# A hand-synchronised single-core kernel for the whole block: fused norms, grouped Mamba scan, output projection and a dense top-2 MoE

A Trainium2 kernel in raw Bass, reviewed for correctness before it was run.

## The reference

~~~python
import numpy as np
import jax
import jax.numpy as jnp
def _softmax(x, axis=-1):
    return jax.nn.softmax(x, axis=axis)
def _gelu(x):
    return jax.nn.gelu(x, approximate=True)
def _silu(x):
    return jax.nn.silu(x)
def _sigmoid(x):
    return jax.nn.sigmoid(x)
def _layernorm(x, axis=-1, eps=1e-05):
    m = jnp.mean(x, axis=axis, keepdims=True)
    v = jnp.var(x, axis=axis, keepdims=True)
    return (x - m) / jnp.sqrt(v + eps)
def _scatter_add(tgt, idx, src, axis=0):
    return tgt.at[idx].add(src)
def _segment_sum(src, seg, n):
    return jax.ops.segment_sum(src, seg, n)
kernel_name = 'mk_metaformer_d1_conv_nchw512_r4_ecfa96'
def setup_inputs(seed: int=0):
    np.random.seed(seed)
    _w = jnp.asarray
    def _rec_inputs():
        import jax
        import jax.numpy as jnp
        _gk = jax.random.key(seed)
        x = 7.22e-05 + 1 * jax.random.normal(jax.random.fold_in(_gk, 1), (4, 128, 16, 16), jnp.float32)
        return x
    x = _rec_inputs()
    def _L0_conv_setup():
        import jax, jax.numpy as jnp
        from jax import lax
        import numpy as np
        INPUT_DIM = 128
        OUTPUT_DIM = 128
        D_STATE = 16
        D_CONV = 4
        EXPAND = 2
        D_MODEL = INPUT_DIM // 4
        D_INNER = EXPAND * D_MODEL
        DT_RANK = (D_MODEL + 15) // 16
        EPS = 1e-05
        def layer_norm(x, g, b):
            mu = jnp.mean(x, axis=-1, keepdims=True)
            var = jnp.mean((x - mu) ** 2, axis=-1, keepdims=True)
            return (x - mu) * lax.rsqrt(var + EPS) * g + b
        def mamba(x, in_proj_w, conv_w, conv_b, x_proj_w, dt_proj_w, dt_proj_b, A_log, D_param, out_proj_w):
            Beff, L, _ = x.shape
            xz = jnp.einsum('bld,ed->ble', x, in_proj_w)
            xi, z = jnp.split(xz, 2, axis=-1)
            xc = lax.conv_general_dilated(xi.transpose(0, 2, 1), conv_w[:, None, :], (1,), [(D_CONV - 1, 0)], feature_group_count=D_INNER)
            xc = jax.nn.silu(xc + conv_b[None, :, None]).transpose(0, 2, 1)
            dbc = jnp.einsum('bld,ed->ble', xc, x_proj_w)
            dt = dbc[..., :DT_RANK]
            Bs = dbc[..., DT_RANK:DT_RANK + D_STATE]
            Cs = dbc[..., DT_RANK + D_STATE:]
            dt = jax.nn.softplus(jnp.einsum('blr,er->ble', dt, dt_proj_w) + dt_proj_b)
            A = -jnp.exp(A_log)
            def step(h, inp):
                dt_t, B_t, C_t, x_t = inp
                dA = jnp.exp(dt_t[:, :, None] * A)
                h = dA * h + (dt_t * x_t)[:, :, None] * B_t[:, None, :]
                y = jnp.einsum('bds,bs->bd', h, C_t)
                return (h, y)
            h0 = jnp.zeros((Beff, D_INNER, D_STATE), x.dtype)
            _, ys = lax.scan(step, h0, (dt.transpose(1, 0, 2), Bs.transpose(1, 0, 2), Cs.transpose(1, 0, 2), xc.transpose(1, 0, 2)))
            y = ys.transpose(1, 0, 2) + xc * D_param
            y = y * jax.nn.silu(z)
            return jnp.einsum('bld,od->blo', y, out_proj_w)
        key = jax.random.key(seed)
        ks = jax.random.split(key, 10)
        inp = {'x': jax.random.normal(ks[0], (4, INPUT_DIM, 16, 16), jnp.float32), 'norm_g': jnp.ones((INPUT_DIM,), jnp.float32), 'norm_b': jnp.zeros((INPUT_DIM,), jnp.float32), 'in_proj_w': jax.random.normal(ks[1], (2 * D_INNER, D_MODEL), jnp.float32) * 0.02, 'conv_w': jax.random.normal(ks[2], (D_INNER, D_CONV), jnp.float32) * 0.2, 'conv_b': jnp.zeros((D_INNER,), jnp.float32), 'x_proj_w': jax.random.normal(ks[3], (DT_RANK + 2 * D_STATE, D_INNER), jnp.float32) * 0.02, 'dt_proj_w': jax.random.normal(ks[4], (D_INNER, DT_RANK), jnp.float32) * 0.1, 'dt_proj_b': jnp.full((D_INNER,), -2.0, jnp.float32), 'A_log': jnp.log(jnp.broadcast_to(jnp.arange(1, D_STATE + 1, dtype=jnp.float32), (D_INNER, D_STATE))), 'D_param': jnp.ones((D_INNER,), jnp.float32), 'out_proj_w': jax.random.normal(ks[5], (D_MODEL, D_INNER), jnp.float32) * 0.02, 'proj_w': jax.random.normal(ks[6], (OUTPUT_DIM, INPUT_DIM), jnp.float32) * 0.02, 'proj_b': jnp.zeros((OUTPUT_DIM,), jnp.float32), 'skip_scale': jnp.ones((1,), jnp.float32)}
        return inp
    _L0_conv_all = _L0_conv_setup()
    _L0_conv_in = {k: v for k, v in _L0_conv_all.items() if k in ('norm_g', 'norm_b', 'in_proj_w', 'conv_w', 'conv_b', 'x_proj_w', 'dt_proj_w', 'dt_proj_b', 'A_log', 'D_param', 'out_proj_w', 'proj_w', 'proj_b', 'skip_scale')}
    del _L0_conv_all
    def _L0_ffn_setup():
        import jax, jax.numpy as jnp
        import numpy as np
        B, S, H, E, F, TOP_K = (4, 512, 128, 16, 256, 2)
        def _moe_forward(inputs, router_w, gate_w, up_w, down_w):
            b, s, h = inputs.shape
            x = inputs.reshape(-1, h)
            T = x.shape[0]
            router_logits = x @ router_w.T
            top_vals, top_idx = jax.lax.top_k(router_logits, TOP_K)
            weights = jax.nn.softmax(top_vals.astype(jnp.float32), axis=-1)
            combine = jnp.zeros((T, router_w.shape[0]), jnp.float32)
            combine = combine.at[jnp.arange(T)[:, None], top_idx].set(weights)
            def step(acc, ew):
                wg, wu, wd, ce = ew
                hid = jax.nn.silu(x @ wg) * (x @ wu)
                y = hid @ wd
                return (acc + ce[:, None] * y, None)
            out0 = jnp.zeros_like(x)
            out, _ = jax.lax.scan(step, out0, (gate_w, up_w, down_w, combine.T))
            return (out.reshape(b, s, h), router_logits, top_idx)
        key = jax.random.key(seed)
        k0, k1, k2, k3, k4 = jax.random.split(key, 5)
        scale = 0.02
        return {'inputs': jax.random.normal(k0, (B, S, H), dtype=jnp.float32), 'router_w': jax.random.normal(k1, (E, H), dtype=jnp.float32) * scale, 'gate_w': jax.random.normal(k2, (E, H, F), dtype=jnp.float32) * scale, 'up_w': jax.random.normal(k3, (E, H, F), dtype=jnp.float32) * scale, 'down_w': jax.random.normal(k4, (E, F, H), dtype=jnp.float32) * scale}
    _L0_ffn_all = _L0_ffn_setup()
    _L0_ffn_in = {k: v for k, v in _L0_ffn_all.items() if k in ('router_w', 'gate_w', 'up_w', 'down_w')}
    del _L0_ffn_all
    return {'x': x, 'L0_conv_norm_g': _L0_conv_in['norm_g'], 'L0_conv_norm_b': _L0_conv_in['norm_b'], 'L0_conv_in_proj_w': _L0_conv_in['in_proj_w'], 'L0_conv_conv_w': _L0_conv_in['conv_w'], 'L0_conv_conv_b': _L0_conv_in['conv_b'], 'L0_conv_x_proj_w': _L0_conv_in['x_proj_w'], 'L0_conv_dt_proj_w': _L0_conv_in['dt_proj_w'], 'L0_conv_dt_proj_b': _L0_conv_in['dt_proj_b'], 'L0_conv_A_log': _L0_conv_in['A_log'], 'L0_conv_D_param': _L0_conv_in['D_param'], 'L0_conv_out_proj_w': _L0_conv_in['out_proj_w'], 'L0_conv_proj_w': _L0_conv_in['proj_w'], 'L0_conv_proj_b': _L0_conv_in['proj_b'], 'L0_conv_skip_scale': _L0_conv_in['skip_scale'], 'L0_ffn_router_w': _L0_ffn_in['router_w'], 'L0_ffn_gate_w': _L0_ffn_in['gate_w'], 'L0_ffn_up_w': _L0_ffn_in['up_w'], 'L0_ffn_down_w': _L0_ffn_in['down_w']}
def reference(x, L0_conv_norm_g, L0_conv_norm_b, L0_conv_in_proj_w, L0_conv_conv_w, L0_conv_conv_b, L0_conv_x_proj_w, L0_conv_dt_proj_w, L0_conv_dt_proj_b, L0_conv_A_log, L0_conv_D_param, L0_conv_out_proj_w, L0_conv_proj_w, L0_conv_proj_b, L0_conv_skip_scale, L0_ffn_router_w, L0_ffn_gate_w, L0_ffn_up_w, L0_ffn_down_w):
    import jax
    import jax.numpy as jnp
    def _L0_conv_ref(x, norm_g, norm_b, in_proj_w, conv_w, conv_b, x_proj_w, dt_proj_w, dt_proj_b, A_log, D_param, out_proj_w, proj_w, proj_b, skip_scale):
        import jax, jax.numpy as jnp
        from jax import lax
        import numpy as np
        INPUT_DIM = 128
        OUTPUT_DIM = 128
        D_STATE = 16
        D_CONV = 4
        EXPAND = 2
        D_MODEL = INPUT_DIM // 4
        D_INNER = EXPAND * D_MODEL
        DT_RANK = (D_MODEL + 15) // 16
        EPS = 1e-05
        def layer_norm(x, g, b):
            mu = jnp.mean(x, axis=-1, keepdims=True)
            var = jnp.mean((x - mu) ** 2, axis=-1, keepdims=True)
            return (x - mu) * lax.rsqrt(var + EPS) * g + b
        def mamba(x, in_proj_w, conv_w, conv_b, x_proj_w, dt_proj_w, dt_proj_b, A_log, D_param, out_proj_w):
            Beff, L, _ = x.shape
            xz = jnp.einsum('bld,ed->ble', x, in_proj_w)
            xi, z = jnp.split(xz, 2, axis=-1)
            xc = lax.conv_general_dilated(xi.transpose(0, 2, 1), conv_w[:, None, :], (1,), [(D_CONV - 1, 0)], feature_group_count=D_INNER)
            xc = jax.nn.silu(xc + conv_b[None, :, None]).transpose(0, 2, 1)
            dbc = jnp.einsum('bld,ed->ble', xc, x_proj_w)
            dt = dbc[..., :DT_RANK]
            Bs = dbc[..., DT_RANK:DT_RANK + D_STATE]
            Cs = dbc[..., DT_RANK + D_STATE:]
            dt = jax.nn.softplus(jnp.einsum('blr,er->ble', dt, dt_proj_w) + dt_proj_b)
            A = -jnp.exp(A_log)
            def step(h, inp):
                dt_t, B_t, C_t, x_t = inp
                dA = jnp.exp(dt_t[:, :, None] * A)
                h = dA * h + (dt_t * x_t)[:, :, None] * B_t[:, None, :]
                y = jnp.einsum('bds,bs->bd', h, C_t)
                return (h, y)
            h0 = jnp.zeros((Beff, D_INNER, D_STATE), x.dtype)
            _, ys = lax.scan(step, h0, (dt.transpose(1, 0, 2), Bs.transpose(1, 0, 2), Cs.transpose(1, 0, 2), xc.transpose(1, 0, 2)))
            y = ys.transpose(1, 0, 2) + xc * D_param
            y = y * jax.nn.silu(z)
            return jnp.einsum('bld,od->blo', y, out_proj_w)
        B, C, H, W = x.shape
        L = H * W
        xf = x.reshape(B, C, L).transpose(0, 2, 1)
        xn = layer_norm(xf, norm_g, norm_b)
        chunks = xn.reshape(B, L, 4, D_MODEL).transpose(2, 0, 1, 3).reshape(4 * B, L, D_MODEL)
        ym = mamba(chunks, in_proj_w, conv_w, conv_b, x_proj_w, dt_proj_w, dt_proj_b, A_log, D_param, out_proj_w)
        ym = ym + skip_scale * chunks
        y = ym.reshape(4, B, L, D_MODEL).transpose(1, 2, 0, 3).reshape(B, L, C)
        y = layer_norm(y, norm_g, norm_b)
        y = jnp.einsum('blc,oc->blo', y, proj_w) + proj_b
        return y.transpose(0, 2, 1).reshape(B, OUTPUT_DIM, H, W)
    def _L0_ffn_ref(inputs, router_w, gate_w, up_w, down_w):
        import jax, jax.numpy as jnp
        import numpy as np
        B, S, H, E, F, TOP_K = (4, 512, 128, 16, 256, 2)
        def _moe_forward(inputs, router_w, gate_w, up_w, down_w):
            b, s, h = inputs.shape
            x = inputs.reshape(-1, h)
            T = x.shape[0]
            router_logits = x @ router_w.T
            top_vals, top_idx = jax.lax.top_k(router_logits, TOP_K)
            weights = jax.nn.softmax(top_vals.astype(jnp.float32), axis=-1)
            combine = jnp.zeros((T, router_w.shape[0]), jnp.float32)
            combine = combine.at[jnp.arange(T)[:, None], top_idx].set(weights)
            def step(acc, ew):
                wg, wu, wd, ce = ew
                hid = jax.nn.silu(x @ wg) * (x @ wu)
                y = hid @ wd
                return (acc + ce[:, None] * y, None)
            out0 = jnp.zeros_like(x)
            out, _ = jax.lax.scan(step, out0, (gate_w, up_w, down_w, combine.T))
            return (out.reshape(b, s, h), router_logits, top_idx)
        out, router_logits, selected_experts = _moe_forward(inputs, router_w, gate_w, up_w, down_w)
        return out
    def _gn(v, G=32, eps=1e-05):
        B_, C_, H_, W_ = v.shape
        g = v.reshape(B_, G, C_ // G, H_, W_)
        m = jnp.mean(g, axis=(2, 3, 4), keepdims=True)
        s = jnp.var(g, axis=(2, 3, 4), keepdims=True)
        return ((g - m) / jnp.sqrt(s + eps)).reshape(v.shape)
    def _ln_c(v, eps=1e-06):
        m = jnp.mean(v, axis=1, keepdims=True)
        s = jnp.var(v, axis=1, keepdims=True)
        return (v - m) / jnp.sqrt(s + eps)
    def _ln_t(v, eps=1e-05):
        m = jnp.mean(v, axis=-1, keepdims=True)
        s = jnp.var(v, axis=-1, keepdims=True)
        return (v - m) / jnp.sqrt(s + eps)
    def _to_tokens(v):
        B_, C_, H_, W_ = v.shape
        return v.reshape(B_, C_, H_ * W_).transpose(0, 2, 1)
    def _from_tokens(t, like):
        B_, C_, H_, W_ = like.shape
        return t.transpose(0, 2, 1).reshape(B_, C_, H_, W_)
    x = x + _L0_conv_ref(_ln_c(x), L0_conv_norm_g, L0_conv_norm_b, L0_conv_in_proj_w, L0_conv_conv_w, L0_conv_conv_b, L0_conv_x_proj_w, L0_conv_dt_proj_w, L0_conv_dt_proj_b, L0_conv_A_log, L0_conv_D_param, L0_conv_out_proj_w, L0_conv_proj_w, L0_conv_proj_b, L0_conv_skip_scale)
    t = _to_tokens(x)
    t = t + _L0_ffn_ref(_ln_t(t), L0_ffn_router_w, L0_ffn_gate_w, L0_ffn_up_w, L0_ffn_down_w)
    x = _from_tokens(t, x)
    return x
_drawn_inputs = setup_inputs
def setup_inputs(seed=0):
    import zlib
    import numpy as np
    out = dict(_drawn_inputs(seed))
    spreads = {'L0_conv_norm_g': (1.0, 0.2),
     'L0_conv_norm_b': (0.0, 0.1),
     'L0_conv_conv_b': (0.0, 0.8),
     'L0_conv_dt_proj_b': (-2.0, 0.6),
     'L0_conv_D_param': (1.0, 0.6),
     'L0_conv_proj_b': (0.0, 0.1)}
    factors = {'L0_conv_in_proj_w': 8.0,
     'L0_conv_conv_w': 8.0,
     'L0_conv_x_proj_w': 8.0,
     'L0_conv_dt_proj_w': 8.0,
     'L0_conv_A_log': 8.0,
     'L0_conv_out_proj_w': 8.0,
     'L0_ffn_router_w': 8.0,
     'L0_ffn_gate_w': 8.0,
     'L0_ffn_up_w': 8.0,
     'L0_ffn_down_w': 8.0}
    for name, (base, spread) in spreads.items():
        noise = np.random.default_rng([zlib.crc32(name.encode()), seed]).standard_normal(out[name].shape)
        drawn = base * np.exp(spread * noise) if base else spread * noise
        out[name] = jnp.asarray(drawn.astype(out[name].dtype))
    for name, factor in factors.items():
        out[name] = (out[name] * factor).astype(out[name].dtype)
    return out
~~~

## The kernel

A first version; none has passed the check yet.

The kernel keeps channels on partitions and tokens on the free axis, packs two Mamba chunks per 128-partition group, and runs the state recurrence as one `tensor_tensor_scan` per state and batch. B, C and the expert weights are broadcast over partitions by selector matmuls in float32r, with each value split into a rounded part and a remainder to keep fp32 accuracy. Softplus is built from Abs, Exp and a short log1p polynomial, so ScalarE stays in one table set. All five engines are ordered by named semaphores, and the eight PSUM banks are reused from phase to phase.

~~~python
from contextlib import ExitStack
import numpy as np
import concourse.bass as bass
from concourse import mybir
P = 128
BATCH, C, T = 4, 128, 256
CHUNKS, DM, DI = 4, 32, 64
PAIRS = CHUNKS // 2
NS = 16
RANK = 2
TAPS = 4
E, F = 16, 256
FH = F // P
HALVES = 2
N = BATCH * T // HALVES
GROUPS = HALVES * PAIRS
DTK = 2 * RANK + 1
LOG1P = (2.00000001, 0.66666317, 0.40024839, 0.27961494, 0.28174741)
BLK = N // P
EPS_IN, EPS = 1e-6, 1e-5
F32, F32R, U32 = mybir.dt.float32, mybir.dt.float32r, mybir.dt.uint32
ALU, ACT = mybir.AluOpType, mybir.ActivationFunctionType
COLS = {}
_at = 0
for _name, _width in (("norm_g", 1), ("norm_b", 1), ("proj_b", 1), ("skip", 1), ("conv_w", TAPS), ("conv_b", 1),
                      ("D", 1), ("A_log", NS), ("in_x", P), ("in_z", P), ("bc", P), ("dt_in", 2 * RANK),
                      ("dt_out", P), ("out", 2 * DM), ("proj", P), ("router", E)):
    COLS[_name] = (_at, _at + _width)
    _at += _width
NPACK = _at
def build(nc, x, params, gate_w, up_w, down_w, out):
    with ExitStack() as ctx:
        def sb(name, shape, dt=F32):
            return ctx.enter_context(nc.sbuf_tensor(name, shape, dt))
        def sem(name):
            return ctx.enter_context(nc.semaphore(name))
        bank = [ctx.enter_context(nc.psum_tensor(f"bank{i}", [P, N], F32)) for i in range(8)]
        X = sb("X", [P, HALVES, N])
        par = sb("par", [P, NPACK])
        Wg = sb("Wg", [P, E, F])
        Wu = sb("Wu", [P, E, F])
        Wd = sb("Wd", [P, E, FH, C])
        mean_w = sb("mean_w", [P, P])
        var_in_w = sb("var_in_w", [P, P])
        eps_in = sb("eps_in", [P, 1])
        eps = sb("eps", [P, 1])
        zero = sb("zero", [P, 1])
        one = sb("one", [P, 1])
        ident = sb("ident", [P, P])
        iota_e = sb("iota_e", [P, BLK, E])
        sel = [sb("sel_B", [P, NS, P], F32R), sb("sel_C", [P, NS, P], F32R)]
        sel_e = sb("sel_e", [P // 2, E, P], F32R)
        A = sb("A", [P, NS])
        xm = sb("xm", [P, HALVES, N])
        sq = sb("sq", [P, HALVES, N])
        chk = sb("chk", [P, HALVES, N])
        xc = sb("xc", [P, GROUPS, N])
        zs = sb("zs", [P, GROUPS, N])
        dtr = sb("dtr", [DTK, GROUPS, N])
        dt = sb("dt", [P, GROUPS, N])
        dtx = sb("dtx", [P, GROUPS, N])
        BC = sb("BC", [P, GROUPS, N], F32R)
        lr = sb("lr", [P, GROUPS, N])
        lw = dtx
        sel_tmp = lr[:].rearrange("p g n -> p (g n)")
        Bs = sb("Bs", [P, 2, N])
        u = sb("u", [P, 2, N])
        h = sb("h", [P, 2, N])
        hc = sb("hc", [P, 2, N])
        y = sb("y", [P, GROUPS, N])
        x1 = sb("x1", [P, HALVES, N])
        tn = sb("tn", [P, HALVES, N])
        L = sb("L", [P, BLK, E])
        top = sb("top", [P, BLK, 8])
        topi = sb("topi", [P, BLK, 8], U32)
        topf = sb("topf", [P, BLK, 2])
        w01 = sb("w01", [P, BLK, 2])
        e1 = sb("e1", [P, BLK, 1])
        oh = sb("oh", [P, 2, BLK, E])
        cpad = sb("cpad", [P, BLK, P // 2])
        CE = sb("CE", [P // 2, HALVES, N], F32R)
        xs = sb("xs", [P, 2, N])
        sg = sb("sg", [P, 2, N])
        hid = sb("hid", [P, 2, FH, N])
        res = sb("res", [P, HALVES, N])
        def p(name):
            a, b = COLS[name]
            return par[:, a:b]
        names = ("x_in0 x_in1 par_in w_in const0 const1 sel0 sel1 selB_r selC_r sele_r A_r cen_r sq_r mean_r var_r ln_r rstd_r "
                 "norm_r chk_r xi_r z_r conv_r xc_r zs_r bc_r dtraw_r dtr_r dtp_r bch_r bcl_r abs_r exp_r ld_r lr_r lz_r lw_r lq_r lp_r "
                 "dt_r dtx_r pB pC Bs_r dA_r u_r scan_r hc_r red_r yg_r y_r op_r y2_r m2_r c2_r s2_r v2_r l2_r r2_r n2_r y3_r "
                 "pj_r x1_r m3_r c3_r s3_r v3_r l3_r r3_r tn_r lg_r L_r top_r topi_r topf_r dif_r ex_r sum_r w0_r w1_r "
                 "eq_r ow_r ce_r tr_r ceh_r cel_r ceb_r xs_r g_r up_r sg_r hid_r yd_r res_r out_d").split()
        S = {n: sem(n) for n in names}
        block = ctx.enter_context(nc.Block())
        @block.sync
        def _(sp):
            for hb in range(HALVES):
                sp.dma_start(X[:, hb, :].rearrange("p (b t) -> p b t", t=T),
                             x[2 * hb:2 * hb + 2].rearrange("b c t -> c b t")).then_inc(S[f"x_in{hb}"], 16)
            for q in range(4):
                es = slice(q * E // 4, (q + 1) * E // 4)
                sp.dma_start(Wg[:, es, :], gate_w[es].rearrange("e h f -> h e f")).then_inc(S["w_in"], 16)
                sp.dma_start(Wu[:, es, :], up_w[es].rearrange("e h f -> h e f")).then_inc(S["w_in"], 16)
                sp.dma_start(Wd[:, es, :, :], down_w[es].rearrange("e (f p) h -> p e f h", p=P)).then_inc(S["w_in"], 16)
            for hb in range(HALVES):
                sp.wait_ge(S["res_r"], hb + 1)
                sp.dma_start(out[2 * hb:2 * hb + 2].rearrange("b c t -> c b t"),
                             res[:, hb, :].rearrange("p (b t) -> p b t", t=T)).then_inc(S["out_d"], 16)
            sp.wait_ge(S["out_d"], 16 * HALVES)
        @block.gpsimd
        def _(pool):
            g = nc.gpsimd
            g.memset(mean_w[:], 1.0 / C).then_inc(S["const0"], 1)
            g.memset(var_in_w[:], (1.0 + EPS) / C).then_inc(S["const0"], 1)
            g.memset(eps_in[:], EPS_IN * EPS).then_inc(S["const0"], 1)
            g.memset(eps[:], EPS).then_inc(S["const0"], 1)
            g.memset(zero[:], 0.0).then_inc(S["const0"], 1)
            g.memset(one[:], 1.0).then_inc(S["const0"], 1)
            g.memset(ident[:], 0.0).then_inc(S["sel0"], 1)
            g.memset(dtr[:], 1.0).then_inc(S["const0"], 1)
            g.memset(cpad[:], 0.0).then_inc(S["const0"], 1)
            g.iota(iota_e[:], pattern=[[0, BLK], [1, E]], base=0, channel_multiplier=0,
                   allow_small_or_imprecise_dtypes=True).then_inc(S["const0"], 1)
            pool.wait_ge(S["sel0"], 1)
            g.affine_select(out=ident[:], in_=ident[:], compare_op=ALU.not_equal, fill=1.0, base=0,
                            pattern=[[-1, P]], channel_multiplier=1).then_inc(S["const1"], 1)
            for k in range(2):
                if k:
                    pool.wait_ge(S["selB_r"], 1)
                g.memset(sel_tmp, 0.0).then_inc(S["sel0"], 1)
                pool.wait_ge(S["sel0"], 2 + k)
                for part in range(2):
                    v = sel_tmp[64 * part + 32 * k:64 * part + 32 * k + 32, :].rearrange(
                        "r (s j d) -> r s j d", s=NS, j=2)
                    g.affine_select(out=v, in_=v, compare_op=ALU.not_equal, fill=1.0, base=0,
                                    pattern=[[-1, NS], [-NS, 2], [0, DI]], channel_multiplier=1).then_inc(S["sel1"], 1)
            pool.wait_ge(S["selC_r"], 1)
            g.memset(sel_tmp[0:64, :], 0.0).then_inc(S["sel0"], 1)
            pool.wait_ge(S["sel0"], 4)
            for part in range(2):
                v = sel_tmp[32 * part:32 * part + E, :].rearrange("r (e m) -> r e m", e=E)
                g.affine_select(out=v, in_=v, compare_op=ALU.not_equal, fill=1.0, base=0,
                                pattern=[[-1, E], [0, P]], channel_multiplier=1).then_inc(S["sel1"], 1)
            for gr in range(GROUPS):
                pool.wait_ge(S["lr_r"], gr + 1)
                g.tensor_tensor(dt[:, gr, :], dt[:, gr, :], lr[:, gr, :], ALU.mult).then_inc(S["lz_r"], 1)
            for gr in range(GROUPS):
                pool.wait_ge(S["dt_r"], gr + 1)
                pool.wait_ge(S["xc_r"], gr + 1)
                g.tensor_tensor(dtx[:, gr, :], dt[:, gr, :], xc[:, gr, :], ALU.mult).then_inc(S["dtx_r"], 1)
            pool.wait_ge(S["dtx_r"], GROUPS)
            for gr in range(GROUPS):
                for s in range(NS):
                    k = gr * NS + s
                    pool.wait_ge(S["Bs_r"], k + 1)
                    if k >= 2:
                        pool.wait_ge(S["scan_r"], 2 * (k - 1))
                    g.tensor_tensor(u[:, k % 2, :], dtx[:, gr, :], Bs[:, k % 2, :], ALU.mult).then_inc(S["u_r"], 1)
        @block.scalar
        def _(act):
            a = nc.scalar
            act.dma_start(par[:], params).then_inc(S["par_in"], 16)
            a.preload_act_table_set("natural_log_exp_and_others")
            act.wait_ge(S["par_in"], 16)
            act.wait_ge(S["const0"], 9)
            a.activation(A[:], p("A_log"), ACT.Exp, bias=zero[:]).then_inc(S["A_r"], 1)
            for hb in range(HALVES):
                act.wait_ge(S["cen_r"], hb + 1)
                a.activation(sq[:, hb, :], xm[:, hb, :], ACT.Square, bias=zero[:]).then_inc(S["sq_r"], 1)
            for hb in range(HALVES):
                act.wait_ge(S["var_r"], hb + 1)
                a.activation(sq[:, hb, :], bank[2 + hb][:], ACT.Ln, bias=eps_in[:]).then_inc(S["ln_r"], 1)
                act.wait_ge(S["ln_r"], hb + 1)
                a.activation(sq[:, hb, :], sq[:, hb, :], ACT.Exp, scale=-0.5, bias=zero[:]).then_inc(S["rstd_r"], 1)
            a.preload_act_table_set("silu_and_others")
            for gr in range(GROUPS):
                act.wait_ge(S["z_r"], gr + 1)
                a.activation(zs[:, gr, :], bank[gr][:], ACT.Silu, bias=zero[:]).then_inc(S["zs_r"], 1)
            for gr in range(GROUPS):
                act.wait_ge(S["conv_r"], TAPS * GROUPS - GROUPS + gr + 1)
                a.activation(xc[:, gr, :], y[:, gr, :], ACT.Silu, bias=p("conv_b")).then_inc(S["xc_r"], 1)
            a.preload_act_table_set("natural_log_exp_and_others")
            for gr in range(GROUPS):
                act.wait_ge(S["dtraw_r"], gr + 1)
                a.activation(dtr[0:2 * RANK, gr, :], bank[gr][0:2 * RANK, :], ACT.Copy).then_inc(S["dtr_r"], 1)
                act.wait_ge(S["bc_r"], gr + 1)
                a.activation(BC[:, gr, :], bank[4 + gr][:], ACT.Copy).then_inc(S["bch_r"], 1)
            for gr in range(GROUPS):
                act.wait_ge(S["dtp_r"], gr + 1)
                a.activation(dt[:, gr, :], bank[gr][:], ACT.Abs, bias=zero[:]).then_inc(S["abs_r"], 1)
                act.wait_ge(S["abs_r"], gr + 1)
                a.activation(dt[:, gr, :], dt[:, gr, :], ACT.Exp, scale=-1.0, bias=zero[:]).then_inc(S["exp_r"], 1)
            for gr in range(GROUPS):
                act.wait_ge(S["lz_r"], gr + 1)
                a.activation(lw[:, gr, :], dt[:, gr, :], ACT.Square, bias=zero[:]).then_inc(S["lw_r"], 1)
            act.wait_ge(S["A_r"], 2)
            act.wait_ge(S["dt_r"], GROUPS)
            for gr in range(GROUPS):
                for s in range(NS):
                    k = gr * NS + s
                    if k >= 2:
                        act.wait_ge(S["scan_r"], 2 * (k - 1))
                    a.activation(bank[k % 2][:], dt[:, gr, :], ACT.Exp, scale=A[:, s:s + 1],
                                 bias=zero[:]).then_inc(S["dA_r"], 1)
                    act.wait_ge(S["pB"], k + 1)
                    if k >= 2:
                        act.wait_ge(S["u_r"], k - 1)
                    a.activation(Bs[:, k % 2, :], bank[2 + k % 2][:], ACT.Copy).then_inc(S["Bs_r"], 1)
            for c_r, v_r, s_r, l_r, r_r, b0 in (("c2_r", "v2_r", "s2_r", "l2_r", "r2_r", 2),
                                                ("c3_r", "v3_r", "s3_r", "l3_r", "r3_r", 6)):
                for hb in range(HALVES):
                    act.wait_ge(S[c_r], hb + 1)
                    a.activation(sq[:, hb, :], xm[:, hb, :], ACT.Square, bias=zero[:]).then_inc(S[s_r], 1)
                for hb in range(HALVES):
                    act.wait_ge(S[v_r], hb + 1)
                    a.activation(sq[:, hb, :], bank[b0 + hb][:], ACT.Ln, bias=eps[:]).then_inc(S[l_r], 1)
                    act.wait_ge(S[l_r], hb + 1)
                    a.activation(sq[:, hb, :], sq[:, hb, :], ACT.Exp, scale=-0.5, bias=zero[:]).then_inc(S[r_r], 1)
            for hb in range(HALVES):
                act.wait_ge(S["dif_r"], hb + 1)
                a.activation(e1[:], e1[:], ACT.Exp, bias=zero[:]).then_inc(S["ex_r"], 1)
                act.wait_ge(S["tr_r"], BLK * (hb + 1))
                a.activation(CE[:, hb, :], bank[2 + hb][0:64, :], ACT.Copy).then_inc(S["ceh_r"], 1)
            a.preload_act_table_set("silu_and_others")
            for hb in range(HALVES):
                for e in range(E):
                    for f in range(FH):
                        k = (hb * E + e) * FH + f
                        act.wait_ge(S["g_r"], k + 1)
                        if k >= 2:
                            act.wait_ge(S["hid_r"], k - 1)
                        a.activation(sg[:, f, :], bank[f][:], ACT.Silu, bias=zero[:]).then_inc(S["sg_r"], 1)
        @block.vector
        def _(dve):
            v = nc.vector
            dve.wait_ge(S["sel1"], 2)
            v.tensor_copy(sel[0][:].rearrange("p s m -> p (s m)"), sel_tmp).then_inc(S["selB_r"], 1)
            for hb in range(HALVES):
                dve.wait_ge(S["mean_r"], hb + 1)
                v.tensor_tensor(xm[:, hb, :], X[:, hb, :], bank[hb][:], ALU.subtract).then_inc(S["cen_r"], 1)
            dve.wait_ge(S["A_r"], 1)
            v.tensor_scalar(A[:], A[:], -1.0, None, ALU.mult).then_inc(S["A_r"], 1)
            dve.wait_ge(S["sel1"], 4)
            v.tensor_copy(sel[1][:].rearrange("p s m -> p (s m)"), sel_tmp).then_inc(S["selC_r"], 1)
            for hb in range(HALVES):
                dve.wait_ge(S["rstd_r"], hb + 1)
                v.tensor_tensor(xm[:, hb, :], xm[:, hb, :], sq[:, hb, :], ALU.mult).then_inc(S["norm_r"], 1)
            dve.wait_ge(S["par_in"], 16)
            for hb in range(HALVES):
                dve.wait_ge(S["norm_r"], hb + 1)
                v.tensor_scalar(chk[:, hb, :], xm[:, hb, :], p("norm_g"), p("norm_b"), ALU.mult, ALU.add)\
                    .then_inc(S["chk_r"], 1)
            cw = COLS["conv_w"][0]
            for tap in range(TAPS):
                for gr in range(GROUPS):
                    w = par[:, cw + TAPS - 1 - tap:cw + TAPS - tap]
                    src = bank[4 + gr][:].rearrange("p (b t) -> p b t", t=T)[:, :, 0:T - tap]
                    dst = y[:, gr, :].rearrange("p (b t) -> p b t", t=T)[:, :, tap:T]
                    if tap == 0:
                        dve.wait_ge(S["xi_r"], gr + 1)
                        v.tensor_scalar(dst, src, w, None, ALU.mult).then_inc(S["conv_r"], 1)
                    else:
                        dve.wait_ge(S["conv_r"], (tap - 1) * GROUPS + gr + 1)
                        v.scalar_tensor_tensor(dst, src, w, dst, ALU.mult, ALU.add).then_inc(S["conv_r"], 1)
            dve.wait_ge(S["sel1"], 6)
            v.tensor_copy(sel_e[:].rearrange("p e m -> p (e m)"), sel_tmp[0:64, :]).then_inc(S["sele_r"], 1)
            for gr in range(GROUPS):
                dve.wait_ge(S["bch_r"], gr + 1)
                v.tensor_tensor(BC[64:128, gr, :], bank[4 + gr][64:128, :], BC[64:128, gr, :].bitcast(F32),
                                ALU.subtract).then_inc(S["bcl_r"], 1)
            dve.wait_ge(S["sele_r"], 1)
            for gr in range(GROUPS):
                dve.wait_ge(S["exp_r"], gr + 1)
                v.tensor_scalar(lr[:, gr, :], dt[:, gr, :], 2.0, None, ALU.add).then_inc(S["ld_r"], 1)
                dve.wait_ge(S["ld_r"], gr + 1)
                v.reciprocal(lr[:, gr, :], lr[:, gr, :]).then_inc(S["lr_r"], 1)
            for gr in range(GROUPS):
                dve.wait_ge(S["lw_r"], gr + 1)
                v.tensor_scalar(lr[:, gr, :], lw[:, gr, :], LOG1P[4], LOG1P[3], ALU.mult, ALU.add).then_inc(S["lq_r"], 1)
            for i in (None, 2, 1):
                for gr in range(GROUPS):
                    dve.wait_ge(S["lq_r"], (0 if i is None else 3 - i) * GROUPS + gr + 1)
                    v.scalar_tensor_tensor(lr[:, gr, :], lr[:, gr, :], 0.0 if i is None else LOG1P[i], lw[:, gr, :],
                                           ALU.add, ALU.mult).then_inc(S["lq_r"], 1)
            for gr in range(GROUPS):
                dve.wait_ge(S["lq_r"], 3 * GROUPS + gr + 1)
                v.scalar_tensor_tensor(lr[:, gr, :], lr[:, gr, :], LOG1P[0], dt[:, gr, :], ALU.add, ALU.mult)\
                    .then_inc(S["lp_r"], 1)
            for gr in range(GROUPS):
                dve.wait_ge(S["lp_r"], gr + 1)
                v.scalar_tensor_tensor(dt[:, gr, :], bank[gr][:], 0.0, lr[:, gr, :], ALU.max, ALU.add)\
                    .then_inc(S["dt_r"], 1)
            def weigh(k):
                dve.wait_ge(S["pC"], k + 1)
                dve.wait_ge(S["scan_r"], 2 * (k + 1))
                if k >= 2:
                    dve.wait_ge(S["red_r"], k - 1)
                v.tensor_tensor(hc[:, k % 2, :], h[:, k % 2, :], bank[4 + k % 2][:], ALU.mult).then_inc(S["hc_r"], 1)
            def finish_group(gr):
                dve.wait_ge(S["red_r"], NS * (gr + 1))
                v.scalar_tensor_tensor(y[:, gr, :], xc[:, gr, :], p("D"), bank[6 + gr % 2][:], ALU.mult, ALU.add)\
                    .then_inc(S["yg_r"], 1)
                dve.wait_ge(S["yg_r"], gr + 1)
                v.tensor_tensor(y[:, gr, :], y[:, gr, :], zs[:, gr, :], ALU.mult).then_inc(S["y_r"], 1)
            for gr in range(GROUPS):
                for s in range(NS):
                    k = gr * NS + s
                    dve.wait_ge(S["dA_r"], k + 1)
                    dve.wait_ge(S["u_r"], k + 1)
                    if k >= 2:
                        dve.wait_ge(S["hc_r"], k - 1)
                    for b in range(2):
                        t = slice(b * T, (b + 1) * T)
                        v.tensor_tensor_scan(h[:, k % 2, t], bank[k % 2][:, t], u[:, k % 2, t], 0.0,
                                             ALU.mult, ALU.add).then_inc(S["scan_r"], 1)
                    if k:
                        weigh(k - 1)
                    if gr and s == 3:
                        finish_group(gr - 1)
            weigh(GROUPS * NS - 1)
            finish_group(GROUPS - 1)
            for hb in range(HALVES):
                dve.wait_ge(S["op_r"], hb + 1)
                v.scalar_tensor_tensor(chk[:, hb, :], chk[:, hb, :], p("skip"), bank[hb][:], ALU.mult, ALU.add)\
                    .then_inc(S["y2_r"], 1)
            for hb in range(HALVES):
                dve.wait_ge(S["m2_r"], hb + 1)
                v.tensor_tensor(xm[:, hb, :], chk[:, hb, :], bank[4 + hb][:], ALU.subtract).then_inc(S["c2_r"], 1)
            for hb in range(HALVES):
                dve.wait_ge(S["r2_r"], hb + 1)
                v.tensor_tensor(xm[:, hb, :], xm[:, hb, :], sq[:, hb, :], ALU.mult).then_inc(S["n2_r"], 1)
            for hb in range(HALVES):
                dve.wait_ge(S["n2_r"], hb + 1)
                v.tensor_scalar(chk[:, hb, :], xm[:, hb, :], p("norm_g"), p("norm_b"), ALU.mult, ALU.add)\
                    .then_inc(S["y3_r"], 1)
            for hb in range(HALVES):
                dve.wait_ge(S["pj_r"], hb + 1)
                v.scalar_tensor_tensor(x1[:, hb, :], bank[hb][:], p("proj_b"), X[:, hb, :], ALU.add, ALU.add)\
                    .then_inc(S["x1_r"], 1)
            for hb in range(HALVES):
                dve.wait_ge(S["m3_r"], hb + 1)
                v.tensor_tensor(xm[:, hb, :], x1[:, hb, :], bank[4 + hb][:], ALU.subtract).then_inc(S["c3_r"], 1)
            for hb in range(HALVES):
                dve.wait_ge(S["r3_r"], hb + 1)
                v.tensor_tensor(tn[:, hb, :], xm[:, hb, :], sq[:, hb, :], ALU.mult).then_inc(S["tn_r"], 1)
            for hb in range(HALVES):
                dve.wait_ge(S["lg_r"], hb + 1)
                v.tensor_copy(L[:].rearrange("p b e -> p (b e)"), bank[hb][:, 0:BLK * E]).then_inc(S["L_r"], 1)
                dve.wait_ge(S["L_r"], hb + 1)
                for b in range(BLK):
                    v.max(top[:, b, :], L[:, b, :]).then_inc(S["top_r"], 1)
                for b in range(BLK):
                    dve.wait_ge(S["top_r"], BLK * hb + b + 1)
                    v.max_index(topi[:, b, :], top[:, b, :], L[:, b, :]).then_inc(S["topi_r"], 1)
                dve.wait_ge(S["topi_r"], BLK * (hb + 1))
                v.tensor_copy(topf[:], topi[:, :, 0:2]).then_inc(S["topf_r"], 1)
                v.tensor_tensor(e1[:], top[:, :, 1:2], top[:, :, 0:1], ALU.subtract).then_inc(S["dif_r"], 1)
                dve.wait_ge(S["ex_r"], hb + 1)
                v.tensor_scalar(w01[:, :, 0:1], e1[:], 1.0, None, ALU.add).then_inc(S["sum_r"], 1)
                dve.wait_ge(S["sum_r"], hb + 1)
                v.reciprocal(w01[:, :, 0:1], w01[:, :, 0:1]).then_inc(S["w0_r"], 1)
                dve.wait_ge(S["w0_r"], hb + 1)
                v.tensor_tensor(w01[:, :, 1:2], e1[:], w01[:, :, 0:1], ALU.mult).then_inc(S["w1_r"], 1)
                dve.wait_ge(S["topf_r"], hb + 1)
                dve.wait_ge(S["w1_r"], hb + 1)
                for i in range(2):
                    v.tensor_tensor(oh[:, i], iota_e[:], topf[:, :, i:i + 1].broadcast_to([P, BLK, E]), ALU.is_equal)\
                        .then_inc(S["eq_r"], 1)
                for i in range(2):
                    dve.wait_ge(S["eq_r"], 2 * hb + i + 1)
                    v.tensor_tensor(oh[:, i], oh[:, i], w01[:, :, i:i + 1].broadcast_to([P, BLK, E]), ALU.mult)\
                        .then_inc(S["ow_r"], 1)
                dve.wait_ge(S["ow_r"], 2 * hb + 2)
                if hb:
                    dve.wait_ge(S["tr_r"], BLK * hb)
                for part in range(2):
                    v.tensor_tensor(cpad[:, :, 32 * part:32 * part + E], oh[:, 0], oh[:, 1], ALU.add)\
                        .then_inc(S["ce_r"], 1)
                dve.wait_ge(S["ceh_r"], hb + 1)
                v.tensor_tensor(CE[32:64, hb, :], bank[2 + hb][32:64, :], CE[32:64, hb, :].bitcast(F32), ALU.subtract)\
                    .then_inc(S["cel_r"], 1)
            def scale_tokens(hb, e):
                k = hb * E + e
                dve.wait_ge(S["ceb_r"], k + 1)
                if k >= 2:
                    dve.wait_ge(S["up_r"], FH * (k - 1))
                v.tensor_tensor(xs[:, k % 2, :], tn[:, hb, :], bank[5 + k % 2][:], ALU.mult).then_inc(S["xs_r"], 1)
            scale_tokens(0, 0)
            for hb in range(HALVES):
                for e in range(E):
                    for f in range(FH):
                        k = (hb * E + e) * FH + f
                        if f == 1 and hb * E + e + 1 < HALVES * E:
                            scale_tokens((hb * E + e + 1) // E, (e + 1) % E)
                        dve.wait_ge(S["up_r"], k + 1)
                        dve.wait_ge(S["sg_r"], k + 1)
                        if k >= 2 * FH:
                            dve.wait_ge(S["yd_r"], k - 2 * FH + 1)
                        v.tensor_tensor(hid[:, e % 2, f, :], sg[:, f, :], bank[2 + f][:], ALU.mult)\
                            .then_inc(S["hid_r"], 1)
                dve.wait_ge(S["yd_r"], (hb + 1) * E * FH)
                v.tensor_tensor(res[:, hb, :], x1[:, hb, :], bank[4][:], ALU.add).then_inc(S["res_r"], 1)
        @block.tensor
        def _(pe):
            t = nc.tensor
            pe.wait_ge(S["const0"], 2)
            def mm(o, w, r, name, start=True, stop=True):
                return t.matmul(o, w, r, start=start, stop=stop).then_inc(S[name], 1)
            for hb in range(HALVES):
                pe.wait_ge(S[f"x_in{hb}"], 16)
                mm(bank[hb][:], mean_w[:], X[:, hb, :], "mean_r")
            for hb in range(HALVES):
                pe.wait_ge(S["sq_r"], hb + 1)
                mm(bank[2 + hb][:], var_in_w[:], sq[:, hb, :], "var_r")
            pe.wait_ge(S["par_in"], 16)
            for hb in range(HALVES):
                pe.wait_ge(S["chk_r"], hb + 1)
                for q in range(PAIRS):
                    rows = slice(64 * q, 64 * q + 64)
                    mm(bank[4 + 2 * hb + q][:], p("in_x")[rows], chk[rows, hb, :], "xi_r")
            pe.wait_ge(S["cen_r"], HALVES)
            pe.wait_ge(S["ln_r"], HALVES)
            for hb in range(HALVES):
                for q in range(PAIRS):
                    rows = slice(64 * q, 64 * q + 64)
                    mm(bank[2 * hb + q][:], p("in_z")[rows], chk[rows, hb, :], "z_r")
            for gr in range(GROUPS):
                pe.wait_ge(S["xc_r"], gr + 1)
                pe.wait_ge(S["zs_r"], gr + 1)
                mm(bank[gr][0:2 * RANK, :], p("dt_in"), xc[:, gr, :], "dtraw_r")
                mm(bank[4 + gr][:], p("bc"), xc[:, gr, :], "bc_r")
            for gr in range(GROUPS):
                pe.wait_ge(S["dtr_r"], gr + 1)
                mm(bank[gr][:], p("dt_out")[0:DTK], dtr[:, gr, :], "dtp_r")
            pe.wait_ge(S["selB_r"], 1)
            pe.wait_ge(S["selC_r"], 1)
            pe.wait_ge(S["const1"], 1)
            pe.wait_ge(S["bcl_r"], GROUPS)
            pe.wait_ge(S["dt_r"], GROUPS)
            def reduce_state(k):
                pe.wait_ge(S["hc_r"], k + 1)
                gr, s = divmod(k, NS)
                if s == 0 and gr >= 2:
                    pe.wait_ge(S["yg_r"], gr - 1)
                mm(bank[6 + gr % 2][:], ident[:], hc[:, k % 2, :], "red_r", s == 0, s == NS - 1)
            for gr in range(GROUPS):
                for s in range(NS):
                    k = gr * NS + s
                    if k >= 2:
                        pe.wait_ge(S["Bs_r"], k - 1)
                    mm(bank[2 + k % 2][:], sel[0][:, s, :], BC[:, gr, :], "pB")
                    if k >= 2:
                        pe.wait_ge(S["hc_r"], k - 1)
                    mm(bank[4 + k % 2][:], sel[1][:, s, :], BC[:, gr, :], "pC")
                    if k >= 2:
                        reduce_state(k - 2)
            reduce_state(GROUPS * NS - 2)
            reduce_state(GROUPS * NS - 1)
            for hb in range(HALVES):
                for q in range(PAIRS):
                    pe.wait_ge(S["y_r"], 2 * hb + q + 1)
                    o = t.matmul(bank[hb][64 * q:64 * q + 64, :], p("out"), y[:, 2 * hb + q, :], start=True, stop=True)
                o.then_inc(S["op_r"], 1)
            for hb in range(HALVES):
                pe.wait_ge(S["y2_r"], hb + 1)
                mm(bank[4 + hb][:], mean_w[:], chk[:, hb, :], "m2_r")
            for hb in range(HALVES):
                pe.wait_ge(S["s2_r"], hb + 1)
                mm(bank[2 + hb][:], mean_w[:], sq[:, hb, :], "v2_r")
            for hb in range(HALVES):
                pe.wait_ge(S["y3_r"], hb + 1)
                mm(bank[hb][:], p("proj"), chk[:, hb, :], "pj_r")
            for hb in range(HALVES):
                pe.wait_ge(S["x1_r"], hb + 1)
                mm(bank[4 + hb][:], mean_w[:], x1[:, hb, :], "m3_r")
            for hb in range(HALVES):
                pe.wait_ge(S["s3_r"], hb + 1)
                mm(bank[6 + hb][:], mean_w[:], sq[:, hb, :], "v3_r")
            for hb in range(HALVES):
                pe.wait_ge(S["tn_r"], hb + 1)
                for b in range(BLK):
                    o = t.matmul(bank[hb][:, b * E:(b + 1) * E], tn[:, hb, b * P:(b + 1) * P], p("router"),
                                 start=True, stop=True)
                o.then_inc(S["lg_r"], 1)
            for hb in range(HALVES):
                pe.wait_ge(S["ce_r"], 2 * (hb + 1))
                for b in range(BLK):
                    t.transpose(bank[2 + hb][0:64, b * P:(b + 1) * P], cpad[:, b, :], ident[:]).then_inc(S["tr_r"], 1)
            pe.wait_ge(S["cel_r"], HALVES)
            pe.wait_ge(S["sele_r"], 1)
            pe.wait_ge(S["w_in"], 16 * 12)
            pe.wait_ge(S["tn_r"], HALVES)
            def spread(k):
                if k >= 2:
                    pe.wait_ge(S["xs_r"], k - 1)
                mm(bank[5 + k % 2][:], sel_e[:, k % E, :], CE[:, k // E, :], "ceb_r")
            def down(k):
                hb, e = divmod(k, E)
                for f in range(FH):
                    pe.wait_ge(S["hid_r"], FH * k + f + 1)
                    mm(bank[4][:], Wd[:, e, f, :], hid[:, e % 2, f, :], "yd_r",
                       e == 0 and f == 0, e == E - 1 and f == FH - 1)
            spread(0)
            for hb in range(HALVES):
                for e in range(E):
                    k = hb * E + e
                    if k + 1 < HALVES * E:
                        spread(k + 1)
                    for f in range(FH):
                        if k:
                            pe.wait_ge(S["sg_r"], FH * (k - 1) + f + 1)
                        mm(bank[f][:], Wg[:, e, f * P:(f + 1) * P], tn[:, hb, :], "g_r")
                    pe.wait_ge(S["xs_r"], k + 1)
                    for f in range(FH):
                        if k:
                            pe.wait_ge(S["hid_r"], FH * (k - 1) + f + 1)
                        mm(bank[2 + f][:], Wu[:, e, f * P:(f + 1) * P], xs[:, k % 2, :], "up_r")
                    if k and e == 1 and hb:
                        pe.wait_ge(S["res_r"], hb)
                    if e:
                        down(k - 1)
                down(hb * E + E - 1)
def kernel(**inputs):
    import concourse.bacc as bacc
    from concourse.bass_utils import run_bass_kernel_spmd as run
    a = {k.removeprefix("L0_"): np.asarray(v) for k, v in inputs.items()}
    par = np.zeros((P, NPACK), np.float32)
    def put(name, m, row=0, col=0):
        c0 = COLS[name][0] + col
        par[row:row + m.shape[0], c0:c0 + m.shape[1]] = m
    put("norm_g", a["conv_norm_g"][:, None])
    put("norm_b", a["conv_norm_b"][:, None])
    put("proj_b", a["conv_proj_b"][:, None])
    put("skip", np.broadcast_to(a["conv_skip_scale"][:, None], (P, 1)))
    put("proj", a["conv_proj_w"].T)
    put("router", a["ffn_router_w"].T)
    for j in range(2):
        for name, key in (("conv_b", "conv_conv_b"), ("D", "conv_D_param")):
            put(name, a[key][:, None], DI * j)
        put("conv_w", a["conv_conv_w"], DI * j)
        put("A_log", a["conv_A_log"], DI * j)
        put("dt_in", a["conv_x_proj_w"].T[:, 0:RANK], DI * j, RANK * j)
        put("dt_out", a["conv_dt_proj_w"].T, RANK * j, DI * j)
        put("dt_out", a["conv_dt_proj_b"][None, :], 2 * RANK, DI * j)
        put("out", a["conv_out_proj_w"].T, DI * j, DM * j)
        for part in range(2):
            for i in range(2):
                put("bc", a["conv_x_proj_w"].T[:, RANK + NS * i:RANK + NS * (i + 1)], DI * j, 64 * part + 32 * i + NS * j)
    for q in range(CHUNKS):
        put("in_x", a["conv_in_proj_w"].T[:, 0:DI], DM * q, DI * (q % 2))
        put("in_z", a["conv_in_proj_w"].T[:, DI:2 * DI], DM * q, DI * (q % 2))
    arrays = {"x": np.ascontiguousarray(a["x"].reshape(BATCH, C, T)), "params": par, "gate_w": a["ffn_gate_w"],
              "up_w": a["ffn_up_w"], "down_w": a["ffn_down_w"]}
    nc = bacc.Bacc("TRN2", target_bir_lowering=False, num_devices=1)
    args = [nc.dram_tensor(k, v.shape, F32, kind="ExternalInput").ap() for k, v in arrays.items()]
    out = nc.dram_tensor("out", (BATCH, C, T), F32, kind="ExternalOutput").ap()
    build(nc, *args, out)
    r = run(nc, [arrays], core_ids=[0])
    return r.results[0]["out"].reshape(BATCH, C, 16, 16)
~~~

## The check

The check is the build for the chip, then a run in the instruction-level simulator with its race detector on. The run must end, and the outputs must be finite and agree with the reference within bounds. The ways it can end:

A. it passes
B. a data race: two accesses to the same memory (SBUF, PSUM or DRAM) that nothing orders, a PSUM bank conflict among them
C. a semaphore race: a wait that different increments can meet, or an increment or clear that is not ordered with a wait and can change what the wait sees
D. deadlock or hang: instructions wait on each other for ever, whether the build finds the cycle, the simulator stops, or the run times out
E. NaN or inf turns up in an output or on the way
F. wrong values: finite, but they differ from the reference by more than the check allows
G. a read of memory that was never written or still holds another tile's data, or an access out of bounds
H. the build refuses the kernel: no space, an operand or instruction that the hardware rules do not allow, or a check of the builder such as low-precision accumulation
I. the chip stops the program with an error

## The review, before the run

**Space.** The SBUF tensors sum to about 211,800 bytes per partition, about 211,940 with 32-byte rounding. The Trainium skill's SBUF page leaves roughly 208 KiB (212,992) after the descriptor scratch. It fits with about 1 KiB spare, helped by `lw = dtx` and by `sel_tmp` lying over `lr`.

**Aliases.**
- `sel_tmp`: each GpSimd refill waits on `selB_r` or `selC_r`. VectorE writes `lr` only after `dve.wait_ge(S["sele_r"], 1)`.
- `lw`/`dtx`: GpSimd writes `dtx` after `dt_r`, which follows VectorE's last read of `lw`.

**Banks before the scan.**
- z goes to banks 0–3 after `cen_r` and `ln_r` reach 2, so the mean and variance readers are done.
- `bc` overwrites bank `4+gr` after `xc_r`, which needs `conv_r` at 12+gr+1, the last tap of that group.
- `dt_out` overwrites bank `gr` after `dtr_r`. The value stays there until `dt_r`, and both PE and ScalarE wait for `dt_r` to reach 4 before reusing banks 0–3.

**Scan, k = 0..63.**
- Banks 0/1: ScalarE waits `scan_r >= 2*(k-1)`, so both scans of k-2 are finished.
- Banks 2/3: PE waits `Bs_r >= k-1`. Banks 4/5: PE waits `hc_r >= k-1`.
- `Bs` is guarded by `u_r`, `u` by `scan_r`, `h` by `hc_r`, and `hc` by `red_r`; each leaves two slots in flight.
- Banks 6/7: group gr restarts only after `yg_r >= gr-1`.
- Liveness: for gr < 3, `finish_group(gr)` runs at k = 16(gr+1)+3 and needs reduction 16gr+15. PE issues that at k = 16(gr+1)+1, and it needs only a `weigh` that has already run. No cycle appears.
- The output projection into banks 0/1 follows `reduce_state(63)`, hence all 128 scans.

**Norms and router.** Each bank is rewritten only after its reader's semaphore, directly or through a chain. `cpad` is refilled after `tr_r >= 4`. `cel_r` comes after `ceh_r`, so ScalarE and VectorE never share a bank unordered. `const0` reaches exactly 9, and VectorE inherits that through `A_r`.

**MoE.** `w_in` is 12×16 = 192, waited in full. `hid` reuse waits `yd_r >= k-3`, which is the use four steps back. `xs` waits `up_r`, and `sg` waits `hid_r >= k-1`. Bank 4 restarts at k = 16, inside PE trip 17, after `res_r >= 1`. `scale_tokens(16)` runs before the first `res`, and `spread(16)` was issued at k = 15, so the half boundary does not block.

**Accumulation.** Only the reductions in banks 6/7 and `down` in bank 4 span several matmuls. Nothing else starts a group there meanwhile, which satisfies the zero-region rule on the Trainium skill's PSUM page.

**Layouts and arithmetic.**
- The two input norms fold to v(1+e2)+e1·e2, matching `var_in_w` and `eps_in`.
- Tap indexing `TAPS - 1 - tap` is causal and unflipped.
- Selector rows 64·part+32·k+s+16·j match the packed `bc` columns.
- The log1p polynomial at z = 1 gives 0.693147.
- A reaches −16^8, about −4.3e9. Exp of such products falls to 0, with no infinity.
- Scaling tokens before the up projection is linear, so the combine weight lands correctly.

**Operand rules.** No VectorE instruction has two PSUM tensor inputs. Partition starts are 0, 32, 64 or 96, and paired inputs share a start. Both operands of each float32r matmul are written as F32R by their producers.

**Uninitialised reads.** `dtr` row 4 and the gaps in `cpad` are memset. Tap 0 writes all of `y`. Every PSUM read covers written elements.

**Least trust.** The `affine_select` views starting at partitions 32, 64 and 96 assume that the channel index counts from the view's start. After that come the 1 KiB of SBUF slack and a possible top-2 flip on a near tie among 1024 tokens.

A 0.65, B 0.05, C 0.03, D 0.03, E 0.02, F 0.09, G 0.02, H 0.10, I 0.01

Forecast: A

## The result

The version passed the check.

## Why

The version passed. No earlier try and no run with a part left out is shown, so what follows comes from the code, with the pass as agreement.

**Scan banks.** ScalarE writes the decay into `bank[k % 2]` after `act.wait_ge(S["scan_r"], 2 * (k - 1))`. Each trip makes two scans, one per batch, so 2(k-1) means both scans of trip k-2 are done. With `k - 1` in place of the product, the bank could be overwritten while VectorE still read it (not run).

PE reuses `bank[2 + k % 2]` after `Bs_r` reaches k-1, and `bank[4 + k % 2]` after `hc_r` reaches k-1. `weigh` reuses `hc` only after `red_r` reaches k-1. The `pC` it also waits for stands before `reduce_state(k - 2)` on PE, so `pC` alone would not protect that slot.

**Handover into the scan.** Banks 0–3 hold the pre-activation of dt until `v.scalar_tensor_tensor(dt[:, gr, :], bank[gr][:], 0.0, lr[:, gr, :], ALU.max, ALU.add)` reads it. PE's own `pe.wait_ge(S["dt_r"], GROUPS)` is what holds back the first `pB` writes to banks 2 and 3. Without it, groups 2 and 3 could lose their input (not run).

**Aliases.** `lw = dtx` is safe because GpSimd writes `dtx` only after `dt_r`, and VectorE reads `lw` for that group earlier in its own order. Waiting on `xc_r` alone would let the product overwrite the polynomial's argument. `sel_tmp` lies over `lr`; VectorE writes `lr` only after its last selector copy, through `dve.wait_ge(S["sele_r"], 1)`.

**Rounded part and remainder.** ScalarE writes all 128 rows of `BC` rounded. VectorE then replaces rows 64–127 by the difference, after `bch_r`, and PE waits for `bcl_r` to reach 4. The selector adds both halves. Leaving out the subtraction would roughly double B and C. `CE` follows the same pattern with `ceh_r` and `cel_r`.

**Selectors.** The `affine_select` views for C start at partitions 32 and 96. If the channel index counted absolute partitions, s+16j would never reach those rows. The C selector would then be all zeros and the scan's contribution would vanish. The pass fits a count from the view's start.

**Accumulation.** `red_r` groups start with `s == 0` in alternating banks 6 and 7. The MoE sum starts with `e == 0 and f == 0` in bank 4. No other group is open in those banks at the time, so the zero-region rule on the Trainium skill's PSUM page is kept.

**MoE boundary.** PE issues `spread(16)` in trip k=15, so `scale_tokens(16)` can finish before the first `res`. `down(16)` comes in PE trip 17, after `res_r` reaches 1. Its wait for `hid_r` to reach 33 already lies behind that `res` in VectorE's order, so the explicit wait is a second guard.

**Numerics.** `var_in_w` and `eps_in` give v(1+e2)+e1·e2, the exact fold of the two input norms. Softplus uses max(x,0) plus log1p(exp(-|x|)), so its exponential stays at or below one. Very negative decay exponents only give zero.

The evidence does not settle how close the outputs came to the bounds or how near the router came to a tie. It also does not show which guards could be dropped.

## On a chip

The Trainium skill's ScalarE page gives a measured maximum of 165 ULP for exp over [1,2), and Ln and Exp feed the norms whose output picks the top two experts, so a near tie could fall the other way than in the reference. The chip's float32r rounding and the run time are open; nothing shown measures either on a chip.

## The review in hindsight

The forecast was right. The deciding step was the slot accounting in the scan, "ScalarE waits `scan_r >= 2*(k-1)`, so both scans of k-2 are finished", together with the liveness count that places the reduction before `finish_group`. The SBUF total of about 211,800 bytes and the 95 semaphores also hold when recounted.

There is one real weakness. "Each bank is rewritten only after its reader's semaphore, directly or through a chain" covers the whole second half before the MoE without showing a chain. The variance matmul into banks 2 and 3 after the scan, for example, has no direct wait on `Bs_r`. It is safe because `Bs_r` leads to `u_r`, then `scan_r`, then `hc_r`, which PE awaits in `reduce_state(63)`. Writing that out would have closed the point from the code.

The place named as deserving least trust, the `affine_select` views that start at partitions 32, 64 and 96, proved harmless in the simulator.

## What to carry to other kernels

When hand-written semaphores guard two-slot buffers, count increments per trip first: a step that increments its semaphore twice per trip needs a doubled threshold. Where no direct wait names a bank's last reader, write out the chain of semaphores that reaches it. In PSUM, also check that no second accumulation group starts in a bank and quadrant while another is open, since the Trainium skill's PSUM page says such a fault gives wrong numbers without an error.
